# A change to a kernel

A Trainium2 kernel in raw Bass. Each change is traced through the code before it is run; then its result is given, and at the end why.

## The inputs

From the reference program:

~~~python
kernel_name = 'mk_flamingo_gated_d2_seqx_r8_10b4d6'
~~~

The reference program's inputs, by name, type and shape:

~~~text
x: float32 [4, 256, 256]
ctx_1024: float32 [4, 1601, 128]
mask_BxS2_bf1: bool [4, 1601]
g_xattn: float32 [2]
g_ffn: float32 [2]
L0_xattn_Wq: float32 [256, 256]
L0_xattn_bq: float32 [256]
L0_xattn_Wk: float32 [128, 256]
L0_xattn_bk: float32 [256]
L0_xattn_Wv: float32 [128, 256]
L0_xattn_bv: float32 [256]
L0_xattn_Wkv_dca: float32 [128, 512]
L0_xattn_bkv_dca: float32 [512]
L0_xattn_qn_w: float32 [16]
L0_xattn_qn_b: float32 [16]
L0_xattn_kn_w: float32 [16]
L0_xattn_kn_b: float32 [16]
L0_xattn_kn_dca_w: float32 [16]
L0_xattn_kn_dca_b: float32 [16]
L0_xattn_Wo: float32 [256, 256]
L0_xattn_bo: float32 [256]
L0_ffn_sw1: float32 [128, 256]
L0_ffn_swg: float32 [128, 256]
L0_ffn_sw2: float32 [256, 128]
L0_ffn_rw1: float32 [16, 128, 64]
L0_ffn_rwg: float32 [16, 128, 64]
L0_ffn_rw2: float32 [16, 64, 128]
L0_ffn_Wg: float32 [16, 256]
L0_ffn_Wdown: float32 [64, 256]
L0_ffn_Wup: float32 [256, 64]
L0_ffn_biases: float32 [16]
L1_xattn_Wq: float32 [256, 2048]
L1_xattn_Wk: float32 [128, 1024]
L1_xattn_Wv: float32 [128, 1024]
L1_xattn_Wo: float32 [2048, 256]
L1_ffn_W_up: float32 [1024, 256]
L1_ffn_W_gate: float32 [1024, 256]
L1_ffn_W_down: float32 [256, 1024]
~~~

## The kernel

This version passes the check below. Parts that the changes do not touch are left out, as marked.

~~~python
from contextlib import ExitStack
import concourse.bass as bass
from concourse import mybir
F32 = mybir.dt.float32
BF16 = mybir.dt.bfloat16
U8 = mybir.dt.uint8
ALU = mybir.AluOpType
ACT = mybir.ActivationFunctionType
AX = mybir.AxisListType
B, S, D, KD = 4, 256, 256, 128
PR0 = [1, 1, 1, 2]
FOLD0 = 4
WST = 2
LEAD = 17
S2, NDCA = 1601, 16
NMAIN = S2 - NDCA
NKT = 13
TAIL = S2 - 12 * 128
TMAIN = NMAIN - 12 * 128
H = 16
NT = B * S // 128
E = 16
SCALE1 = 1.0 / float(128.0 ** 0.5)
NEG = 1e30
INS = ["x", "ctxT", "ctxk", "mrow", "mcol", "mtail", "gates", "wk0", "wv0", "wo0", "bo0", "prm",
       "sw1T", "swgT", "sw2T", "rw1T", "rwgT", "rw2T", "WgT", "WdT", "WuT", "bias_e",
       "wqT1", "wkT1", "wvT1", "wo1", "wup", "wgate", "wdown", "ident", "seld", "rsel"]
class Lane:
    def __init__(self, eng, sem):
        self.eng, self.sem, self.n, self.seen = eng, sem, 0, {}
    def wait(self, *after):
        for t in after:
            if t is None:
                continue
            if isinstance(t, list):
                self.wait(*t)
                continue
            sem, v = t
            if self.seen.get(id(sem), 0) < v:
                self.seen[id(sem)] = v
                self.eng.wait_ge(sem, v)
    def do(self, f, *after, sig=True):
        self.wait(*after)
        ins = f()
        if not sig:
            return None
        self.n += 1
        ins.then_inc(self.sem, 1)
        return (self.sem, self.n)
    def last(self):
        return (self.sem, self.n) if self.n else None
def program(nc, a, out):
    root = ExitStack()
    with root:
        def sem(name):
            return root.enter_context(nc.semaphore(name))
        engines = (("pe", nc.tensor), ("dve", nc.vector), ("act", nc.scalar), ("pool", nc.gpsimd), ("sp", nc.sync))
        pe, dve, act, pool, sp = (Lane(e, sem("s_" + n)) for n, e in engines)
        V, T, A, G = nc.vector, nc.tensor, nc.scalar, nc.gpsimd
        nd = [0]
        arena = root.enter_context(nc.sbuf_tensor("arena", [128, 207 * 256], F32))
        class Region:
            def __init__(self, lo, hi=207 * 1024):
                self.at, self.hi = lo, hi
        keep = Region(0)
        def sb(name, shape, dt=F32, region=keep):
            n = 1
            for v in shape[1:]:
                n *= v
            size = (n * {F32: 4, BF16: 2, U8: 1}[dt] + 63) // 64 * 64
            lo = region.at
            region.at += size
            assert region.at <= region.hi, (name, region.at, region.hi)
            t_ = arena[0:shape[0], lo // 4:(lo + size) // 4]
            if dt != F32:
                t_ = t_.bitcast(dt)
            t_ = t_[:, 0:n]
            if len(shape) > 2:
                ax = "abcde"[:len(shape) - 1]
                t_ = t_.rearrange(f"p ({' '.join(ax)}) -> p {' '.join(ax)}", **dict(zip(ax, shape[1:])))
            return t_
        def load(dst, src, *after, lane=None):
            nd[0] += 1
            s = sem(f"d{nd[0]}")
            lane = lane or sp
            lane.wait(*after)
            eng = nc.sync if lane is sp else nc.gpsimd
            eng.dma_start(dst, src).then_inc(s, 16)
            return (s, 16)
        class Counted:
            def __init__(self, name):
                self.s, self.n = sem(name), 0
            def start(self, dst, src, *after):
                sp.wait(*after)
                self.n += 16
                nc.sync.dma_start(dst, src).then_inc(self.s, 16)
                return (self.s, self.n)
        def mm(out_, lhsT, rhs, *after, start=True, stop=True, sig=True):
            return pe.do(lambda: T.matmul(out_, lhsT, rhs, start=start, stop=stop, skip_group_check=True),
                         *after, sig=sig)
        def tp(out_, in_, idn, *after, sig=True):
            return pe.do(lambda: T.transpose(out_, in_, idn), *after, sig=sig)
        def barrier():
            ts = [l.last() for l in (pe, dve, act, pool)]
            for l in (pe, dve, act, pool, sp):
                l.wait(ts)
        BK = [root.enter_context(nc.psum_tensor(f"BK{i}", [128, 512], F32)) for i in range(8)]
        BANKS = [b_[:, :] for b_ in BK]
        MB = [BK[4], BK[5]]
        MI = BK[7]
        MBf = [None, None]
        x_sb = sb("x_sb", [128, NT, D])
        idn = sb("idn", [128, 128])
# ... lines 114 to 125 left out
        def ln_batch(b, hold, key, done):
            sl = slice(2 * b, 2 * b + 2)
            t = None
            for i in (2 * b, 2 * b + 1):
                t1 = dve.do(lambda: V.bn_stats(bns[:, i, :], x_sb[:, i, :]), x_tok[i], xnf[0])
                t = dve.do(lambda: V.bn_aggr(mv[:, i, :], bns[:, i, :]), t1)
            t = act.do(lambda: A.activation(rsq[:, sl], mv[:, sl, 1], ACT.Sqrt, bias=cst[:, 0:1]), t, t_c0)
            yield
            tr = dve.do(lambda: V.reciprocal(rst[:, sl], rsq[:, sl]), t)
            for k, i in enumerate((2 * b, 2 * b + 1)):
                t = dve.do(lambda: V.tensor_scalar(xn[:, k, :], x_sb[:, i, :], mv[:, i, 0:1], rst[:, i:i + 1],
                                                   ALU.subtract, ALU.mult), tr, xnf[0])
            yield
            for k in range(2):
                for c in range(2):
                    j = 2 * c + k
                    t1 = tp(BK[7][:, 128 * j:128 * j + 128], xn[:, k, 128 * c:128 * c + 128], idn[:, :], t, hold[key],
                            t_id, sig=(k + c == 2))
            xnf[0] = t1
            hold[key] = done[b] = act.do(lambda: A.copy(xnT[:, :, 256 * b:256 * b + 256],
                                                        BK[7][:, :].rearrange("p (c n) -> p c n", c=2)), t1)
            yield
        KB = 1024
# ... lines 149 to 164 left out
        Q = sb("Q", [128, 2, 8, 512], BF16, L0b)
# ... lines 166 to 173 left out
        NP = 6
# ... lines 175 to 180 left out
        on = sb("on", [128, 16, 16], F32, L0a)
# ... lines 182 to 202 left out
        for lo, hi in ((0, 2), (2, 7)):
            wk3 = wk[:, lo:hi, :].rearrange("p a (h d) -> p (a h) d", d=16)
            ws = wsum[:, 16 * lo:16 * hi]
            t = dve.do(lambda: V.tensor_reduce(ws, wk3, AX.X, ALU.add), t_wk)
            t_wkc.append(dve.do(lambda: V.scalar_tensor_tensor(
                out=wk3, in0=ws.unsqueeze(2).to_broadcast([128, 16 * (hi - lo), 16]), scalar=-1.0 / 16, in1=wk3,
                op0=ALU.mult, op1=ALU.add), t))
        t_rsb = act.do(lambda: A.copy(rsb[:, :, :, :].rearrange("p a b n -> p (a b) n"), rsf), t_rs)
        t_va = []
        for i in range(2):
            t_va.append(pool.do(lambda: G.memset(va[:, i, 0:12, :, 16:17], 1.0)))
            t = pool.do(lambda: G.memset(va[:, i, 12, :, :], 0.0))
            t_va.append(pool.do(lambda: G.memset(va[0:TMAIN, i, 12, :, 16:17], 1.0), t))
        t_q0 = pool.do(lambda: G.memset(Q[:, :, :, :], 0.0))
        t_ss = pool.do(lambda: G.memset(ss[:, :, :], 16.0))
        t_pv0 = dve.do(lambda: V.memset(BK[6][:, :], 0.0))
        t_vone = []
        for i in range(2):
            t_vone.append(dve.do(lambda: V.tensor_scalar(vd[0:TAIL, i, :, 16:17], va[0:TAIL, i, 0, :, 16:17],
                                                         prm[0:TAIL, 8:9], None, ALU.mult), t_va, t_prm))
        lnx = {}
        def grp(ap):
            return ap.rearrange("p (h d) -> p h d", d=16)
        fr = {"bank": {7: None}, "X": [None, None], "xi": 0, "bi": 0, "sq": [t_rsb, t_rsb], "si": 0, "kt": None, "qt": None,
              "kc": None, "kcq": None, "ss": t_ss, "kst": [None, None], "va": [None, None], "Q": [None, None],
              "ctx": [None, None], "PV": t_pv0}
        ktok, qtok, vtok, rowtok0 = {}, {}, {}, {}
        def prep(b, banks):
# ... lines 231 to 233 left out
            def bank():
                i = banks[fr["bi"] % len(banks)]
                fr["bi"] += 1
                return i, BK[i], fr["bank"].get(i)
            def stats(lo, hi, n, t):
                k = fr["si"] % 2
                fr["si"] += 1
                s4 = sq[0:n, 4 * k:4 * k + hi - lo, :]
                t1 = act.do(lambda: A.activation(s4, kc[0:n, lo:hi, :], ACT.Square), t, fr["sq"][k])
                yield
                if b == 0:
                    fr["sq"][k] = dve.do(lambda: V.tensor_reduce(
                        ss[0:n, lo:hi, :], s4.rearrange("p k (h d) -> p k h d", d=16), AX.X, ALU.add), t1, fr["ss"])
                    return fr["sq"][k]
                sv = s4.rearrange("p k (h d) -> p (k h) d", d=16)
                for w in (8, 4, 2):
                    t1 = pool.do(lambda: G.tensor_tensor(sv[:, :, 0:w], sv[:, :, 0:w], sv[:, :, w:2 * w], ALU.add), t1)
                fr["sq"][k] = pool.do(lambda: G.tensor_tensor(
                    ss[0:n, lo:hi, :].rearrange("p k h -> p (k h)").unsqueeze(2), sv[:, :, 0:1], sv[:, :, 1:2], ALU.add),
                    t1, fr["ss"])
                return fr["sq"][k]
            def queries():
                yield from ln_batch(b, fr["bank"], 7, lnx)
                for t2 in range(2):
                    i, bk, bf_ = bank()
                    tok = b * S + t2 * 128
                    mm(bk[:, 0:256], xnT[:, 0, tok:tok + 128], wk[:, 2, :], bf_, lnx[b], t_wkc[1], start=True, stop=False, sig=False)
                    t = mm(bk[:, 0:256], xnT[:, 1, tok:tok + 128], wk[:, 3, :], start=False, stop=True)
                    fr["bank"][i] = t = dve.do(lambda: V.tensor_tensor(kc[:, 14 + t2, :], bk[:, 0:256], wk[:, 6, :],
                                                                       ALU.add), t, fr["kcq"])
                    tq0.append(t)
                    yield
            st, tq0 = [], []
# ... lines 267 to 307 left out
            def scaled(lo, hi, n):
                v = kc[0:n, lo:hi, :].rearrange("p k (h d) -> p (k h) d", d=16)
                eng, ob = (pool, G) if b else (dve, V)
                return eng.do(lambda: ob.tensor_tensor(
                    v, v, ss[0:n, lo:hi, :].rearrange("p k h -> p (k h)").unsqueeze(2)
                    .to_broadcast([n, (hi - lo) * 16, 16]), ALU.mult), t_r)
# ... lines 314 to 317 left out
            def scale_out(bk, i, fill, n, wcol):
                k = fr["xi"] % 2
                fr["xi"] += 1
                fr["bank"][i] = tx = act.do(lambda: A.activation(
                    Xt[:, k, 0:n], bk, ACT.Identity, scale=prm[:, wcol:wcol + 1], bias=prm[:, wcol + 1:wcol + 2]), fill,
                    t_prm, fr["X"][k])
                return k, n, tx
            def split(x_, hi, lo, after):
                k, n, tx = x_
                th = dve.do(lambda: V.tensor_copy(hi, Xt[:, k, 0:n]), tx, after)
                eng, ob = (pool, G) if n > 100 and b else (dve, V)
                fr["X"][k] = eng.do(lambda: ob.tensor_tensor(lo, Xt[:, k, 0:n], hi, ALU.subtract), th)
                return fr["X"][k]
# ... lines 331 to 401 left out
        rowd = [nc.dram_tensor(f"rowd{i}", (16, 128), BF16, kind="Internal").ap() for i in range(2)]
# ... lines 403 to 493 left out
        def out0(b, qd, tpv):
            fr["PV"] = t = act.do(lambda: A.copy(oT[:, :], BK[6][:, :]), tpv, oTf[0])
            yield
            MI_ = BK[7]
# ... lines 498 to 532 left out
            yield
        def chain(*gens):
            for g in gens:
                if g is not None:
                    yield from g
# ... lines 538 to 579 left out
        def router_parts(l_rw):
            old = [pe.last(), act.last(), dve.last()]
            t_rh = pool.do(lambda: G.tensor_copy(rwh[:, :, :], rwf[:, :, :]), *l_rw, old)
            return t_rh, pool.do(lambda: G.tensor_tensor(rwl[:, :, :], rwf[:, :, :], rwh[:, :, :], ALU.subtract), t_rh)
        preps = {0: prep(0, [0, 1, 2, 3, 7])}
        def need(b, p):
            while (b, p) not in ktok:
                next(preps[b])
        LAG0 = 2
        NS0 = 16 * NKT
        mxs = chain(*[max0(g // 4, g % 4, need) for g in range(16)])
        og, nmx, ln0 = iter(()), [0], {}
        def maxima(half):
            while nmx[0] * 26 < (2 * (s_ + LEAD) + half) * 29:
                next(mxs, None)
                nmx[0] += 1
        for s_ in range(-LEAD, NS0 + LAG0):
            kt = s_ % 13
            b, qd = s_ // 52, (s_ // 13) % 4
            if s_ >= 0 and s_ < NS0:
                while (b, qd) not in rowtok0:
                    next(mxs)
                    nmx[0] += 1
                if kt == 0 and qd == 0:
                    for _ in preps[b]:
                        pass
                    if b == B - 1:
                        lf = moe_loads(fr["kst"][0], fr["ctx"][0])
# ... lines 608 to 611 left out
                for _ in range(PR0[s_ % 4]):
                    if b + 1 < B:
                        next(preps[b + 1], None)
            elif s_ < 0:
                next(preps[0], None)
                next(preps[0], None)
            maxima(1)
            if LAG0 <= s_:
                t = value0(s_ - LAG0, lambda: maxima(2))
                sv = s_ - LAG0
                if sv % 13 == 12:
                    for _ in og:
                        pass
                    bv, qv = sv // 52, (sv // 13) % 4
                    og = chain(out0(bv, qv, t), ln_batch(bv, fr["bank"], 7, ln0) if qv == 3 else None)
                    next(og)
                else:
                    next(og, None)
            maxima(2)
        for _ in og:
            pass
        barrier()
        l_w1, l_wd, l_wg, l_be, l_am, l_rw, l_sel, l_r2, l_w2, l_wu = lf
        bf = [None] * 8
        M1 = sb("M1", [128, 2, H, 128], F32, MN)
        N1 = sb("N1", [128, H, D], F32, MN)
        cth = sb("cth", [128, B, S2], BF16, CT)
        ctl = sb("ctl", [128, B, S2], BF16, CT)
        wq1 = sb("wq1", [128, H, D], F32, W1)
# ... lines 641 to 651 left out
        def fold(hs):
            for h in hs:
                for dt in range(2):
                    mm(BANKS[7][:, 128 * dt:128 * dt + 128], wq1[:, h, 128 * dt:128 * dt + 128], wk1[:, h // 2, :], l_wq,
                       l_wk, bf[7], sig=False)
                t = mm(BANKS[7][:, 256:512], wv1[:, h // 2, :], wo1[:, h, :], l_wv, l_wo)
                act.do(lambda: A.copy(M1[:, :, h, :], BANKS[7][:, 0:256].rearrange("p (c n) -> p c n", c=2)), t)
                bf[7] = act.do(lambda: A.copy(N1[:, h, :], BANKS[7][:, 256:512]))
                yield
        def context():
            t_ct = {}
            lc = {0: load(ctf[0], a["ctxT"][0])}
            for b in range(B):
                if b + 1 < B:
                    lc[b + 1] = load(ctf[(b + 1) % 2], a["ctxT"][b + 1], t_ct.get(b - 1), t_rl)
                for _ in range(4):
                    yield
                th = dve.do(lambda: V.tensor_copy(cth[:, b, :], ctf[b % 2]), lc[b])
                t_ct[b] = pool.do(lambda: G.tensor_tensor(ctl[:, b, :], ctf[b % 2], cth[:, b, :], ALU.subtract), th)
                yield
        t_sel = dve.do(lambda: V.tensor_copy(sel[:, :, :], seF[:, 0:E].unsqueeze(2).to_broadcast([128, E, 128])), l_sel)
        for i in range(NT):
            for c in range(2):
                t = mm(BANKS[6][:, 16 * i:16 * i + 16], xnT[:, c, 128 * i:128 * i + 128], wg_[:, c, :], l_wg, ln0[i // 2],
                       start=(c == 0), stop=(c == 1), sig=(c == 1 and i == NT - 1))
        lg = BANKS[6][:, 0:NT * E].rearrange("p (t e) -> p t e", e=E)
        tpr = act.do(lambda: A.activation(pr[:, :, :], lg, ACT.Sigmoid), t)
# ... lines 679 to 681 left out
        t = dve.do(lambda: V.tensor_tensor(pb[:, :, :], pr[:, :, :], be[:, :].unsqueeze(1).to_broadcast([128, NT, E]),
                                           ALU.add), tpr, l_be)
        side = fold(range(H))
        t8 = [dve.do(lambda: V.max(m8[:, i, :], pb[:, i, :]), t) for i in range(NT)]
        HX = {"rr": [None, None], "hh": [None] * 3}
        t_xl, t_hs, xlf = [None, None], [None, None], None
        for ch in range(2):
# ... lines 689 to 701 left out
            t_xl[ch] = xlf = dve.do(lambda: V.scalar_tensor_tensor(
                out=xl[:, ch, :], in0=xlH[:, :], scalar=amk[:, 9:10], in1=xlX[:, :], op0=ALU.mult, op1=ALU.add), t, l_am)
            bf[kb] = t1 = dve.do(lambda: V.tensor_tensor(tt_[:, ch, :], BANKS[kb], r2[:, ch, :], ALU.mult), tr, tm)
            t_hs[ch] = HX["rr"][ch] = pool.do(lambda: G.tensor_tensor(hsh[:, ch, :], tt_[:, ch, :], r2[:, ch, :],
                                                                      ALU.mult), t1, t_rl)
            if ch == 0:
                t9 = [dve.do(lambda: V.match_replace(pw[:, i, :], m8[:, i, :], pb[:, i, :], -3e38), t8[i])
                      for i in range(NT)]
                t = dve.do(lambda: V.tensor_tensor(pb[:, :, :], pb[:, :, :], pw[:, :, :], ALU.not_equal), t9[-1])
                t = dve.do(lambda: V.tensor_tensor(pr[:, :, :], pb[:, :, :], pr[:, :, :], ALU.mult), t)
                t = dve.do(lambda: V.tensor_reduce(sm[:, :], pr[:, :, :], AX.X, ALU.add), t)
                t = dve.do(lambda: V.reciprocal(smr[:, :], sm[:, :]), t)
                t_pw = dve.do(lambda: V.scalar_tensor_tensor(out=pw[:, :, :], in0=pr[:, :, :], scalar=2.5,
                                                             in1=smr[:, :].unsqueeze(2).to_broadcast([128, NT, E]),
                                                             op0=ALU.mult, op1=ALU.mult), t)
        for _ in range(FOLD0):
            next(side)
        t1 = dve.do(lambda: V.tensor_copy(hb[:, 0, :, :], pw[:, :, :]), t_pw)
        t = dve.do(lambda: V.tensor_copy(pw3[:, :, 0, :], hb[:, 0, :, :]), t1)
        t = dve.do(lambda: V.tensor_tensor(pw[:, :, :], pw[:, :, :], pw3[:, :, 0, :], ALU.subtract), t)
        t = dve.do(lambda: V.tensor_copy(hb[:, 1, :, :], pw[:, :, :]), t)
        t = dve.do(lambda: V.tensor_copy(pw3[:, :, 1, :], hb[:, 1, :, :]), t)
        t = dve.do(lambda: V.tensor_tensor(pw3[:, :, 2, :], pw[:, :, :], pw3[:, :, 1, :], ALU.subtract), t)
        t_wT = [None, None]
        for half in range(2):
            for i in range(4):
                tk = 4 * half + i
                tt = tp(BK[6][0:64, 128 * i:128 * i + 128], pw3[:, tk, :, :].rearrange("p a e -> p (a e)"), idn[:, :],
                        t, t_z3, bf[6], sig=(i == 3))
            bf[6] = t_wT[half] = act.do(lambda: A.copy(wT[0:64, 512 * half:512 * half + 512], BK[6][0:64, :]), tt, t_wz)
        ln1, t_ac = {}, [None, None]
        def up(e, ch):
            k = e % 2
            g1, g2, g3 = 3 * k, 3 * k + 1, 3 * k + 2
            for m, gb in ((1, g2), (0, g1)):
                mm(BANKS[gb], rwh[:, m, 128 * e:128 * e + 128], xl[:, ch, :], t_xl[ch], t_rh, bf[gb], start=True,
                   stop=False, sig=False)
                t = mm(BANKS[gb], rwl[:, m, 128 * e:128 * e + 128], xl[:, ch, :], t_rl, start=False, stop=True)
                if m == 1:
                    tg_ = t
            tb = mm(BANKS[g3], sel[:, e, :], wT[:, 512 * ch:512 * ch + 512], t_sel, t_wT[ch], t_wz, bf[g3])
            bf[g2] = t1 = act.do(lambda: A.activation(rr[:, k, :], BANKS[g2], ACT.Relu), tg_, HX["rr"][k])
            t2 = act.do(lambda: A.activation(r2[:, k, :], rr[:, k, :], ACT.Square), t1)
            bf[g1] = HX["rr"][k] = t3 = dve.do(lambda: V.tensor_tensor(tt_[:, k, :], BANKS[g1], r2[:, k, :], ALU.mult),
                                               t2, t)
            s3 = (16 * ch + e) % 3
            bf[g3] = t4 = dve.do(lambda: V.tensor_tensor(hh[:, s3, :], BANKS[g3], tt_[:, k, :], ALU.mult), t3, tb,
                                 HX["hh"][s3])
            return t4
        def tail(ch, banks):
            for i in range(4):
                bk, off = banks[i]
                o = BANKS[bk][:, off:off + 256]
                mm(o, hsh[:, ch, 128 * i:128 * i + 128], w2[:, :], t_hs[ch], l_w2, bf[bk], start=True, stop=False,
                   sig=False)
                t = mm(o, xlX[0:64, 128 * i:128 * i + 128], wu_[0:64, :], t_ac[ch], l_wu, start=False, stop=True)
                tk = 4 * ch + i
                bf[bk] = x_tok[tk] = dve.do(lambda: V.scalar_tensor_tensor(
                    out=x_sb[:, tk, :], in0=o, scalar=tg[:, 2:3], in1=x_sb[:, tk, :], op0=ALU.mult, op1=ALU.add),
                    t, x_tok[tk])
                yield
            HX["acc"] = t
        hist0, ctx_side = [], context()
        for s_ in range(2 * E + 2):
            if s_ < 2 * E:
                hist0.append(up(s_ % E, s_ // E))
            if s_ >= 2:
                p, k = s_ - 2, (s_ - 2) % 3
                HX["hh"][k] = mm(BANKS[6][0:64, :], rw2[:, p % E, :], hh[:, k, :], hist0[p], l_r2, bf[6],
                                 start=(p % E == 0), stop=(p % E == E - 1))
                if p % E == E - 1:
# ... lines 773 to 775 left out
                    if ch == 0:
                        side = chain(side, tail(0, [(7, 0), (7, 256)] * 2), ln_batch(0, bf, 7, ln1),
                                     ln_batch(1, bf, 7, ln1))
            next(side, None)
            next(ctx_side, None)
        for _ in chain(side, ctx_side, tail(1, [(i, 0) for i in range(4)])):
            pass
        barrier()
        CK, L1 = Region(80 * KB, 107 * KB), Region(107 * KB)
# ... lines 785 to 798 left out
        def values(b):
            lk = [load(ckf[:, 0:12, :], a["ctxk"][b, 0:1536, :].rearrange("(k p) d -> p k d", p=128), l_ck.get(b - 1)),
                  load(ckf[0:TAIL, 12, :], a["ctxk"][b, 1536:S2, :])]
            yield
            tk = []
            for m, lo, hi in ((128, 0, 6), (128, 6, 12), (TAIL, 12, 13)):
                th = act.do(lambda: A.copy(ckh[0:m, b, lo:hi, :], ckf[0:m, lo:hi, :]), lk)
                tk.append(pool.do(lambda: G.tensor_tensor(ckl[0:m, b, lo:hi, :], ckf[0:m, lo:hi, :],
                                                          ckh[0:m, b, lo:hi, :], ALU.subtract), th))
                yield
            l_ck[b] = tk
            yield
        ones = sb("ones", [128, 128], F32, L1)
        onb = sb("onb", [128, 128], BF16, L1)
        mrw = sb("mrw", [128, 2, 512], BF16, L1)
        mng = sb("mng", [4, 2, 128], BF16, L1)
        qh = sb("qh", [128, 3, 512], BF16, L1)
        ql = sb("ql", [128, 3, 512], BF16, L1)
        junk = sb("junk", [128, 512], BF16, L1)
        mtl = sb("mtl", [128, 4, TAIL], F32, L1)
        mp1 = sb("mp1", [128, 4, 4], F32, L1)
        mm1 = sb("mm1", [128, 4], F32, L1)
        NR = 4
        P1 = [sb(f"P1_{i}", [128, 512], F32, L1) for i in range(NR)]
        Ph = [sb(f"Ph_{i}", [128, 512], BF16, L1) for i in range(NR)]
        Pl = [sb(f"Pl_{i}", [128, 512], BF16, L1) for i in range(NR)]
        acc = sb("acc", [128, 2, 512], F32, L1)
        dn = sb("dn", [128, 8], F32, L1)
        dg = sb("dg", [128, 4, 128], F32, L1)
        rc = sb("rc", [128, 512], F32, L1)
        oN = sb("oN", [128, H, S], F32, L1)
        tw = [sb(f"tw{i}", [128, 2048], BF16, L1) for i in range(3)]
        wr = sb("wr", [128, 2048], F32, L1)
        qa = sb("qa", [128, 1024], F32, L1)
        qb_ = sb("qb_", [128, 1024], F32, L1)
        asum = sb("asum", [128, 3], F32, L1)
        sc = sb("sc", [128, 3], F32, L1)
        hs_ = sb("hs_", [128, 3, 2], F32, L1)
        on1 = sb("on1", [128, 128], F32, L1)
        t_o1 = pool.do(lambda: G.memset(on1[:, :], 1.0 / (1024 * 256)))
        t_tw = []
        def ternary():
            for i, name in enumerate(("wup", "wgate", "wdown")):
                lw = load(wr[:, :], a[name], t_tw[-1:])
                yield
                t = dve.do(lambda: V.tensor_reduce(asum[:, i:i + 1], wr[:, :], AX.X, ALU.add,
                                                   apply_absolute_value=True), lw)
                yield
                t = mm(PJ[:, 0:1], on1[:, :], asum[:, i:i + 1], t, t_o1, PJf[0])
                PJf[0] = t = dve.do(lambda: V.tensor_scalar(sc[:, i:i + 1], PJ[:, 0:1], 1e-8, None, ALU.add), t)
                t1 = dve.do(lambda: V.tensor_scalar(hs_[:, i, 0:1], sc[:, i:i + 1], 0.5, None, ALU.mult), t)
                t2 = dve.do(lambda: V.tensor_scalar(hs_[:, i, 1:2], sc[:, i:i + 1], -0.5, None, ALU.mult), t)
                yield
                for c in range(2):
                    w_ = slice(1024 * c, 1024 * c + 1024)
                    tp_ = t_tw[-1:]
                    t3 = dve.do(lambda: V.tensor_scalar(qa[:, :], wr[:, w_], hs_[:, i, 0:1], None, ALU.is_gt), t1, tp_)
                    yield
                    t4 = dve.do(lambda: V.tensor_scalar(qb_[:, :], wr[:, w_], hs_[:, i, 1:2], None, ALU.is_lt), t2, tp_)
                    t_tw.append(pool.do(lambda: G.tensor_tensor(tw[i][:, w_], qa[:, :], qb_[:, :], ALU.subtract), t3,
                                        t4))
                    yield
        t_on = pool.do(lambda: G.memset(ones[:, :], 1.0))
        t_ob = pool.do(lambda: G.memset(onb[:, :], 1.0))
        t_mr0 = pool.do(lambda: G.memset(mrw[:, :, :], 0.0))
        S1, PV1, DN1, PJ = [BANKS[0], BANKS[1]], [BANKS[2], BANKS[3]], BANKS[6], BANKS[7]
        S1f, PV1f, DN1f, PJf = [None, None], [None, None], [None], [None]
        MBf = [None, None]
        mask_tok = {}
        l_m8 = [load(mb8[:, :], a["mrow"][0].partition_broadcast(128))]
        mask_free = [None]
        NG = B * 8
        qf = [None] * 3
        qt1 = {}
        row1 = [Counted("s_r1a"), Counted("s_r1b")]
        mrf = [None, None]
        mngf = [None, None]
        rowtok = {}
        def mask_load(b):
            mask_tok[b] = dve.do(lambda: V.tensor_scalar(mbc[:, :], mb8[:, :], 1.0, NEG, ALU.subtract, ALU.mult),
                                 l_m8[0], mask_free[0])
            if b + 1 < B:
                l_m8[0] = load(mb8[:, :], a["mrow"][b + 1].partition_broadcast(128), mask_tok[b])
        def qproj(g):
            b, r = g // 8, g % 3
            for j in range(2):
                h = 2 * (g % 8) + j
                for dt in range(2):
                    t = mm(PJ[:, 256 * j:256 * j + 256], M1[:, dt, h, :], xnT[:, dt, S * b:S * b + S], PJf[0],
                           ln1[b],
                           start=(dt == 0), stop=(dt == 1), sig=(dt == 1))
                yield
            t1 = act.do(lambda: A.copy(qh[:, r, :], PJ), t, qf[r])
            PJf[0] = t2 = dve.do(lambda: V.tensor_tensor(ql[:, r, :], PJ, qh[:, r, :], ALU.subtract), t1)
            qt1[g] = t2
            yield
        mpc = [None]
        jk = [None]
        def max1(g):
            b, r, par = g // 8, g % 3, g % 2
            if g % 8 == 0:
                mask_load(b)
            last = None
            for u in range(4):
                lhs = qh[:, r, 128 * u:128 * u + 128]
                for c in range(3):
                    i = mi[0] % 2
                    mi[0] += 1
                    t = mm(MB[i][:, :], lhs, cth[:, b, 512 * c:512 * c + 512], MBf[i], qt1[g])
                    last = MBf[i] = dve.do(lambda u=u, c=c, i=i: V.tensor_tensor_reduce(
                        out=junk[:, :], in0=MB[i][:, :], in1=mbc[:, 512 * c:512 * c + 512], scale=1.0,
                        scalar=-3e38, op0=ALU.add, op1=ALU.max, accum_out=mp1[:, u, c:c + 1]), t, mask_tok[b], mpc[0],
                        jk[0])
                    jk[0] = last
                    yield
            i = mi[0] % 2
            mi[0] += 1
            for u in range(4):
                t = mm(MB[i][:, TAIL * u:TAIL * u + TAIL], qh[:, r, 128 * u:128 * u + 128], cth[:, b, 1536:S2], MBf[i],
                       sig=(u == 3))
            MBf[i] = t = dve.do(lambda: V.tensor_tensor(
                mtl[:, :, :], MB[i][:, 0:4 * TAIL].rearrange("p (u n) -> p u n", u=4),
                mbc[:, 1536:S2].unsqueeze(1).to_broadcast([128, 4, TAIL]), ALU.add), t)
            t = dve.do(lambda: V.tensor_reduce(mp1[:, :, 3], mtl[:, :, :], AX.X, ALU.max), t)
            mask_free[0] = t
            mpc[0] = t = dve.do(lambda: V.tensor_reduce(mm1[:, :], mp1[:, :, :], AX.X, ALU.max), t, last)
            yield
            t = tp(PJ[0:4, 0:128], mm1[:, :], idn[:, :], t, PJf[0])
            PJf[0] = t = dve.do(lambda: V.tensor_scalar(mng[:, par, :], PJ[0:4, 0:128], -1e20, -1.0, ALU.max, ALU.mult), t,
                                mngf[par])
            yield
            mngf[par] = tw_ = bnc[par].start(rowd[par][0:4, :], mng[:, par, :], t)
            rowtok[g] = row1[par].start(mrw[0:1, par, :], rowd[par][0:4, :].rearrange("(o u) n -> o (u n)", o=1), tw_,
                                        mrf[par], t_mr0)
            yield
        p1f = [None] * NR
        phf = [None] * NR
        LAG = 3
        accf = [None, None]
        p1c = [0]
        rcf = [None]
        MR = [2, 2, 2, 2, 1, 1, 1, 1, 1, 1, 1, 2, 2]
        def scores1(g, kt):
            b, r, par = g // 8, g % 3, g % 2
            n = 128 if kt < 12 else TAIL
            i = stc[0] % 2
            stc[0] += 1
            ks = slice(128 * kt, 128 * kt + n)
            o = S1[i][0:n, :]
            mm(o, cth[:, b, ks], qh[:, r, :], S1f[i], qt1[g], start=True, stop=False, sig=False)
            mm(o, cth[:, b, ks], ql[:, r, :], start=False, stop=False, sig=False)
            mm(o, ctl[:, b, ks], qh[:, r, :], start=False, stop=False, sig=False)
            t = mm(o, onb[:, 0:n], mrw[:, par, :], rowtok[g], start=False, stop=True)
            if kt == NKT - 1:
                qf[r] = mrf[par] = t
            k = p1c[0] % NR
            p1c[0] += 1
            S1f[i] = te = act.do(lambda: A.activation(
                P1[k][0:n, :], o, ACT.Exp, scale=SCALE1, bias=mcb[0:n, b, kt:kt + 1]), t, p1f[k])
            th = act.do(lambda: A.copy(Ph[k][0:n, :], P1[k][0:n, :]), te, phf[k])
            if kt == 1:
                k0, te0 = hist[-1][0], hist[-1][3]
                accd[g] = hist[-1][4] = pool.do(lambda: G.tensor_tensor(acc[:, par, :], P1[k0][:, :], P1[k][:, :],
                                                                        ALU.add), te, te0, accf[par])
            elif kt > 1:
                accd[g] = pool.do(lambda: G.tensor_tensor(acc[0:n, par, :], acc[0:n, par, :], P1[k][0:n, :], ALU.add),
                                  te, accd[g])
            hist.append([k, n, th, te, accd.get(g)])
        def rest1(s_):
            k, n, th, te, tad = hist[s_]
            if s_ % 13 in (2, 5, 8, 11):
                tl = pool.do(lambda: G.tensor_tensor(Pl[k][0:n, :], P1[k][0:n, :], Ph[k][0:n, :], ALU.subtract), th,
                             phf[k])
            else:
                tl = dve.do(lambda: V.tensor_tensor(Pl[k][0:n, :], P1[k][0:n, :], Ph[k][0:n, :], ALU.subtract), th,
                            phf[k])
            hist[s_][2] = tl
            p1f[k] = [tl, tad]
        def value1(s_):
            g, kp = s_ // NKT, s_ % NKT
            b, par = g // 8, g % 2
            k, n, tl, te, _ = hist[s_]
            mm(PV1[par], ckh[0:n, b, kp, :], Ph[k][0:n, :], tl, l_ck[b], PV1f[par], start=(kp == 0), stop=False,
               sig=False)
            mm(PV1[par], ckl[0:n, b, kp, :], Ph[k][0:n, :], start=False, stop=False, sig=False)
            phf[k] = pvt[g] = mm(PV1[par], ckh[0:n, b, kp, :], Pl[k][0:n, :], start=False, stop=(kp == NKT - 1))
# ... lines 985 to 987 left out
        def out1(g):
            b, par = g // 8, g % 2
            ta = accd[g]
            for u in range(4):
                t = mm(DN1[:, 128 * u:128 * u + 128], acc[:, par, 128 * u:128 * u + 128], ones[:, :], ta, DN1f[0],
                       sig=(u == 3))
            accf[par] = t
            t = dve.do(lambda: V.tensor_scalar(dn[:, 0:4], DN1.rearrange("p (u n) -> p u n", u=4)[:, :, 0], 1e-30, None,
                                               ALU.max), t)
            DN1f[0] = t
            t = dve.do(lambda: V.reciprocal(dn[:, 4:8], dn[:, 0:4]), t)
            t = pool.do(lambda: G.tensor_tensor(dg[:, :, :], idn[:, :].unsqueeze(1).to_broadcast([128, 4, 128]),
                                                dn[:, 4:8].unsqueeze(2).to_broadcast([128, 4, 128]), ALU.mult), t, dgf[0])
            yield
            yield
            dgf[0] = t = mm(DN1, ones[:, :], dg[:, :, :].rearrange("p u n -> p (u n)"), t, DN1f[0])
            DN1f[0] = t = act.do(lambda: A.copy(rc[:, :], DN1), t, rcf[0])
            yield
            h = 2 * (g % 8)
            PV1f[par] = rcf[0] = t = dve.do(lambda: V.tensor_tensor(
                oN[:, h:h + 2, :].rearrange("p h n -> p (h n)"), PV1[par], rc[:, :], ALU.mult), t, pvt[g], oNf[0])
            yield
            if g % 8 < 7:
                return
            for t2 in range(2):
                for h in range(H):
                    tt = mm(PJ[:, 0:256], oN[:, h, 128 * t2:128 * t2 + 128], N1[:, h, :], t, PJf[0], start=(h == 0),
                            stop=(h == H - 1), sig=(h == H - 1))
                i = 2 * b + t2
                PJf[0] = x_tok[i] = dve.do(lambda: V.scalar_tensor_tensor(
                    out=x_sb[:, i, :], in0=PJ[:, 0:256], scalar=tg[:, 1:2], in1=x_sb[:, i, :], op0=ALU.mult,
                    op1=ALU.add), tt, x_tok[i])
                yield
            oNf[0] = tt
        for g in range(2):
            for _ in qproj(g):
                pass
        for _ in chain(values(0), max1(0)):
            pass
        ln2 = {}
        bg = chain(values(1), ln_batch(2, PJf, 0, ln1), ln_batch(3, PJf, 0, ln1), values(2), values(3), ternary())
        NS = NG * NKT
        mg = og = iter(())
        for s_ in range(NS + LAG + 1):
            g, kt = s_ // NKT, s_ % NKT
            if kt == 0:
                for _ in mg:
                    pass
                mg = chain(max1(g + 1) if g + 1 < NG else None, qproj(g + 2) if g + 2 < NG else None)
            if kt == LAG + 2 and s_ > NKT:
                for _ in og:
                    pass
                og = chain(out1(g - 1), ln_batch((g - 1) // 8, PJf, 0, ln2) if g % 8 == 0 else None)
            if s_ < NS:
                scores1(g, kt)
            if 1 <= s_ <= NS:
                rest1(s_ - 1)
            for _ in range(MR[kt]):
                next(mg, None)
            if kt > LAG + 1:
                next(og, None)
            if kt % 4 == 1:
                next(bg, None)
            if LAG <= s_ < NS + LAG:
                value1(s_ - LAG)
        for _ in og:
            pass
        for _ in chain(out1(NG - 1), bg):
            pass
        barrier()
        F1 = Region(base, 107 * KB)
        xh = sb("xh", [128, 2, 2, 512], BF16, F1)
        xlo = sb("xlo", [128, 2, 2, 512], BF16, F1)
        NF = 3
        sg = sb("sg", [128, NF, 512], F32, F1)
        u1 = sb("u1", [128, NF, 512], F32, F1)
        hf = sb("hf", [128, NF, 512], F32, F1)
        hhi = sb("hhi", [128, 2, 8, 512], BF16, F1)
        hlo = sb("hlo", [128, 2, 8, 512], BF16, F1)
        fin = sb("fin", [128, NT, D], F32, F1)
        gs = sb("gs", [128, 1], F32, F1)
        bf = [None] * 8
        t_gs = dve.do(lambda: V.tensor_tensor(gs[:, :], tg[:, 3:4], sc[:, 2:3], ALU.mult))
        up = tw[0][:, :].rearrange("p (c e) -> p c e", c=2)
        ga = tw[1][:, :].rearrange("p (c e) -> p c e", c=2)
        dw = tw[2][:, :].rearrange("p (e d) -> p e d", e=8)
        outd = out.rearrange("b (t p) d -> p b t d", p=128)
        stores, t_x2, t_h2, f1f = [], {}, {}, [[None, None] for _ in range(NF)]
        def halves(ch):
            tok = slice(512 * ch, 512 * ch + 512)
            t = act.do(lambda: A.copy(xh[:, ch, :, :], xnT[:, :, tok]), ln2[2 * ch], ln2[2 * ch + 1])
            t_x2[ch] = t, dve.do(lambda: V.tensor_tensor(xlo[:, ch, :, :], xnT[:, :, tok], xh[:, ch, :, :],
                                                         ALU.subtract), t)
            yield
        def hidden(ch, e, k):
            b0, b1 = 2 * k, 2 * k + 1
            es = slice(128 * e, 128 * e + 128)
            for w, bk in ((up, b0), (ga, b1)):
                for x_, tx, c, s0, s1 in ((xh, 0, 0, True, False), (xh, 0, 1, False, False), (xlo, 1, 0, False, False),
                                          (xlo, 1, 1, False, True)):
                    t = mm(BANKS[bk], w[:, c, es], x_[:, ch, c, :], t_x2[ch][tx], bf[bk], start=s0, stop=s1, sig=s1)
                if w is up:
                    tu = t
            t1 = act.do(lambda: A.activation(sg[:, k, :], BANKS[b0], ACT.Sigmoid, scale=sc[:, 0:1]), tu, f1f[k][0])
            bf[b0] = t2 = dve.do(lambda: V.scalar_tensor_tensor(
                out=u1[:, k, :], in0=BANKS[b0], scalar=sc[:, 0:1], in1=sg[:, k, :], op0=ALU.mult, op1=ALU.mult), t1)
            bf[b1] = f1f[k][0] = t3 = dve.do(lambda: V.scalar_tensor_tensor(
                out=hf[:, k, :], in0=BANKS[b1], scalar=sc[:, 1:2], in1=u1[:, k, :], op0=ALU.mult, op1=ALU.mult),
                t2, t, f1f[k][1])
            t4 = act.do(lambda: A.copy(hhi[:, ch, e, :], hf[:, k, :]), t3)
            eng, ob = (pool, G) if e < 6 else (dve, V)
            f1f[k][1] = t5 = eng.do(lambda: ob.tensor_tensor(hlo[:, ch, e, :], hf[:, k, :], hhi[:, ch, e, :],
                                                             ALU.subtract), t4)
            t_h2.setdefault(ch, []).append(t5)
        def project(ch, banks):
            for i in range(4):
                bk, off = banks[i]
                tk = 4 * ch + i
                o = BANKS[bk][:, off:off + 256]
                for e in range(8):
                    for part in (hhi, hlo):
                        t = mm(o, part[:, ch, e, 128 * i:128 * i + 128], dw[:, e, :], t_h2[ch][e], bf[bk],
                               start=(e == 0 and part is hhi), stop=(e == 7 and part is hlo),
                               sig=(e == 7 and part is hlo))
                bf[bk] = tf = dve.do(lambda: V.scalar_tensor_tensor(
                    out=fin[:, tk, :], in0=o, scalar=gs[:, 0:1], in1=x_sb[:, tk, :], op0=ALU.mult, op1=ALU.add), t, t_gs)
                if i % 2:
                    stores.append(load(outd[:, tk // 2, :, :], fin[:, tk - 1:tk + 1, :], tf))
                yield
        side = chain(ln_batch(B - 1, bf, 7, ln2), halves(1))
        next(side)
        for _ in halves(0):
            pass
        next(side)
        for n in range(16):
            ch, e = n // 8, n % 8
            if n == 8:
                for _ in side:
                    pass
                side = project(0, [(6, 0), (7, 0)] * 2)
            hidden(ch, e, n % NF)
            if n in (1, 2, 3, 10, 12, 14):
                next(side, None)
        for _ in chain(side, project(1, [(6, 0), (7, 0), (0, 0), (1, 0)])):
            pass
        sp.wait(stores)
        barrier()
def layout(i):
    import numpy as np
    def f(n):
        return np.asarray(i[n])
    def kt(w, c=2):
        return w.reshape(c, 128, -1).transpose(1, 0, 2)
    z, o = np.zeros, np.ones
    g = "L0_xattn_"
    wm = np.concatenate([f(g + "Wk"), f(g + "Wv")], 1).reshape(128, 16, 2, 16)
    bm = np.concatenate([f(g + "bk"), f(g + "bv")], 0).reshape(16, 2, 16)
    wd, bd = f(g + "Wkv_dca"), f(g + "bkv_dca")
    bc = lambda v: np.broadcast_to(v.reshape(1, 1, 256), (128, 1, 256))
    wk0 = np.concatenate([wm[:, :, 0].reshape(128, 1, 256), wd[:, None, 0:256], kt(f(g + "Wq")),
                          bc(bm[:, 0]), bc(bd[0:256]), bc(f(g + "bq"))], 1)
    wv0 = np.concatenate([wm[:, :, 1].reshape(128, 1, 256), wd[:, None, 256:512], bc(bm[:, 1]), bc(bd[256:512])], 1)
    def col(w):
        return np.tile(w, 8)
    fz = z(128, np.float32)
    om, od = fz.copy(), fz.copy()
    om[[48, 112]] = 1
    od[[49, 113]] = 1
    rsel = z((128, 4, 4, 128), np.float32)
    for p in range(4):
        for r in range(2):
# ... lines 1159 to 1193 left out
    }
    return {k: np.ascontiguousarray(v) for k, v in out.items()}
def kernel(**inputs):
    import concourse.bacc as _bacc
# ... lines 1198 to 1202 left out
    for name in INS:
        v = laid[name]
        arrays[f"in_{name}"] = v
        aps[name] = nc.dram_tensor(f"in_{name}", v.shape, _mybir.dt.from_np(v.dtype), kind="ExternalInput").ap()
    out = nc.dram_tensor("out_0", (4, 256, 256), _mybir.dt.float32, kind="ExternalOutput").ap()
    program(nc, aps, out)
    r = _run(nc, [arrays], core_ids=[0])
    return r.results[0]["out_0"]
~~~

## The check

Each version is built for the chip and then run in the instruction-level simulator with its race detector on. The run must end, and the outputs must be finite and agree with the reference within bounds. A version can fail by a data race, a semaphore race, a deadlock, NaN or inf, wrong values, a read of memory that it has not written, or a refusal by the build. The simulator fills memory that was never written with NaN and refuses most reads of bytes that still belong to an earlier tile. The race detector takes semaphore waits and drains, with what follows from them, as order. Queue order serves between TensorE's matmuls and transposes, except in the row-tile case below; on another engine it does not order a compute instruction's write after an earlier compute instruction's read, whatever the distance. It also counts as data races, when nothing orders them, two engines on one PSUM bank and 32-partition quadrant, reads included; two matmuls from different row tiles of one tiling mode into one bank and quadrant; and two Pool instructions in which different Q7 cores both read or both write the same 16 partitions, the cores being counted from each operand's start partition. A wait on an engine's compute instruction covers its earlier compute instructions. Most reads of SBUF or PSUM bytes last written under another tensor's name are refused, padding included.

## Change 1, to the kernel above

~~~diff
--- before.py
+++ after.py
@@ -12,6 +12,10 @@
 FOLD0 = 4
 WST = 2
 LEAD = 17
+MW = 1
+QW = 2
+LEAD1 = 6
+ITEMS1 = 15 + MW + QW
 S2, NDCA = 1601, 16
 NMAIN = S2 - NDCA
 NKT = 13
@@ -832,6 +836,7 @@
         qa = sb("qa", [128, 1024], F32, L1)
         qb_ = sb("qb_", [128, 1024], F32, L1)
         asum = sb("asum", [128, 3], F32, L1)
+        as4 = sb("as4", [128, 4], F32, L1)
         sc = sb("sc", [128, 3], F32, L1)
         hs_ = sb("hs_", [128, 3, 2], F32, L1)
         on1 = sb("on1", [128, 128], F32, L1)
@@ -841,8 +846,11 @@
             for i, name in enumerate(("wup", "wgate", "wdown")):
                 lw = load(wr[:, :], a[name], t_tw[-1:])
                 yield
-                t = dve.do(lambda: V.tensor_reduce(asum[:, i:i + 1], wr[:, :], AX.X, ALU.add,
-                                                   apply_absolute_value=True), lw)
+                for q in range(4):
+                    t = dve.do(lambda: V.tensor_reduce(as4[:, q:q + 1], wr[:, 512 * q:512 * q + 512], AX.X, ALU.add,
+                                                       apply_absolute_value=True), lw)
+                    yield
+                t = dve.do(lambda: V.tensor_reduce(asum[:, i:i + 1], as4[:, :], AX.X, ALU.add), t)
                 yield
                 t = mm(PJ[:, 0:1], on1[:, :], asum[:, i:i + 1], t, t_o1, PJf[0])
                 PJf[0] = t = dve.do(lambda: V.tensor_scalar(sc[:, i:i + 1], PJ[:, 0:1], 1e-8, None, ALU.add), t)
@@ -869,7 +877,7 @@
         mask_free = [None]
         NG = B * 8
         qf = [None] * 3
-        qt1 = {}
+        qt1, qt1h = {}, {}
         row1 = [Counted("s_r1a"), Counted("s_r1b")]
         mrf = [None, None]
         mngf = [None, None]
@@ -887,11 +895,11 @@
                     t = mm(PJ[:, 256 * j:256 * j + 256], M1[:, dt, h, :], xnT[:, dt, S * b:S * b + S], PJf[0],
                            ln1[b],
                            start=(dt == 0), stop=(dt == 1), sig=(dt == 1))
-                yield
             t1 = act.do(lambda: A.copy(qh[:, r, :], PJ), t, qf[r])
             PJf[0] = t2 = dve.do(lambda: V.tensor_tensor(ql[:, r, :], PJ, qh[:, r, :], ALU.subtract), t1)
-            qt1[g] = t2
-            yield
+            qt1[g], qt1h[g] = t2, t1
+            for _ in range(QW):
+                yield
         mpc = [None]
         jk = [None]
         def max1(g):
@@ -904,7 +912,7 @@
                 for c in range(3):
                     i = mi[0] % 2
                     mi[0] += 1
-                    t = mm(MB[i][:, :], lhs, cth[:, b, 512 * c:512 * c + 512], MBf[i], qt1[g])
+                    t = mm(MB[i][:, :], lhs, cth[:, b, 512 * c:512 * c + 512], MBf[i], qt1h[g])
                     last = MBf[i] = dve.do(lambda u=u, c=c, i=i: V.tensor_tensor_reduce(
                         out=junk[:, :], in0=MB[i][:, :], in1=mbc[:, 512 * c:512 * c + 512], scale=1.0,
                         scalar=-3e38, op0=ALU.add, op1=ALU.max, accum_out=mp1[:, u, c:c + 1]), t, mask_tok[b], mpc[0],
@@ -923,6 +931,8 @@
             mask_free[0] = t
             mpc[0] = t = dve.do(lambda: V.tensor_reduce(mm1[:, :], mp1[:, :, :], AX.X, ALU.max), t, last)
             yield
+            for _ in range(MW):
+                yield
             t = tp(PJ[0:4, 0:128], mm1[:, :], idn[:, :], t, PJf[0])
             PJf[0] = t = dve.do(lambda: V.tensor_scalar(mng[:, par, :], PJ[0:4, 0:128], -1e20, -1.0, ALU.max, ALU.mult), t,
                                 mngf[par])
@@ -937,7 +947,6 @@
         accf = [None, None]
         p1c = [0]
         rcf = [None]
-        MR = [2, 2, 2, 2, 1, 1, 1, 1, 1, 1, 1, 2, 2]
         def scores1(g, kt):
             b, r, par = g // 8, g % 3, g % 2
             n = 128 if kt < 12 else TAIL
@@ -1027,13 +1036,17 @@
         ln2 = {}
         bg = chain(values(1), ln_batch(2, PJf, 0, ln1), ln_batch(3, PJf, 0, ln1), values(2), values(3), ternary())
         NS = NG * NKT
-        mg = og = iter(())
+        og, nm1 = iter(()), [0]
+        mgs = chain(*[gen(g + n) for g in range(NG) for gen, n in ((max1, 1), (qproj, 2)) if g + n < NG])
+        def maxima1(half):
+            while nm1[0] * 26 < (2 * (s_ + LEAD1) + half) * ITEMS1:
+                next(mgs, None)
+                nm1[0] += 1
         for s_ in range(NS + LAG + 1):
             g, kt = s_ // NKT, s_ % NKT
-            if kt == 0:
-                for _ in mg:
-                    pass
-                mg = chain(max1(g + 1) if g + 1 < NG else None, qproj(g + 2) if g + 2 < NG else None)
+            while g < NG and g not in rowtok:
+                next(mgs)
+                nm1[0] += 1
             if kt == LAG + 2 and s_ > NKT:
                 for _ in og:
                     pass
@@ -1042,14 +1055,14 @@
                 scores1(g, kt)
             if 1 <= s_ <= NS:
                 rest1(s_ - 1)
-            for _ in range(MR[kt]):
-                next(mg, None)
+            maxima1(1)
             if kt > LAG + 1:
                 next(og, None)
             if kt % 4 == 1:
                 next(bg, None)
             if LAG <= s_ < NS + LAG:
                 value1(s_ - LAG)
+            maxima1(2)
         for _ in og:
             pass
         for _ in chain(out1(NG - 1), bg):
@@ -1089,11 +1102,18 @@
                 if w is up:
                     tu = t
             t1 = act.do(lambda: A.activation(sg[:, k, :], BANKS[b0], ACT.Sigmoid, scale=sc[:, 0:1]), tu, f1f[k][0])
+            rest()
             bf[b0] = t2 = dve.do(lambda: V.scalar_tensor_tensor(
                 out=u1[:, k, :], in0=BANKS[b0], scalar=sc[:, 0:1], in1=sg[:, k, :], op0=ALU.mult, op1=ALU.mult), t1)
             bf[b1] = f1f[k][0] = t3 = dve.do(lambda: V.scalar_tensor_tensor(
                 out=hf[:, k, :], in0=BANKS[b1], scalar=sc[:, 1:2], in1=u1[:, k, :], op0=ALU.mult, op1=ALU.mult),
                 t2, t, f1f[k][1])
+            late.append((ch, e, k, t3))
+        late = []
+        def rest():
+            if not late:
+                return
+            ch, e, k, t3 = late.pop()
             t4 = act.do(lambda: A.copy(hhi[:, ch, e, :], hf[:, k, :]), t3)
             eng, ob = (pool, G) if e < 6 else (dve, V)
             f1f[k][1] = t5 = eng.do(lambda: ob.tensor_tensor(hlo[:, ch, e, :], hf[:, k, :], hhi[:, ch, e, :],
@@ -1115,9 +1135,9 @@
                     stores.append(load(outd[:, tk // 2, :, :], fin[:, tk - 1:tk + 1, :], tf))
                 yield
         side = chain(ln_batch(B - 1, bf, 7, ln2), halves(1))
-        next(side)
         for _ in halves(0):
             pass
+        next(side)
         next(side)
         for n in range(16):
             ch, e = n // 8, n % 8
@@ -1128,6 +1148,7 @@
             hidden(ch, e, n % NF)
             if n in (1, 2, 3, 10, 12, 14):
                 next(side, None)
+        rest()
         for _ in chain(side, project(1, [(6, 0), (7, 0), (0, 0), (1, 0)])):
             pass
         sp.wait(stores)
~~~

### Trace

1. Hunks in order.
 - Constants MW=1, QW=2, LEAD1=6, ITEMS1=18.
 - New SBUF tile `as4` [128,4] in L1.
 - `ternary`: one 2048-wide reduce becomes four 512-wide ones into `as4`, then a reduce into `asum`.
 - `qproj`: yields between the halves of PJ (BK7) go; `qt1h` (ACT token) is added; QW yields at the end.
 - `max1`: its matmuls wait on `qt1h[g]`; MW extra yield before the transpose into PJ.
 - `MR` and the per-group drain go; one chain `mgs` is paced by `maxima1`.
 - `hidden`: the hhi/hlo half moves to `rest()`, one call later.
 - `halves(0)` moves before the first `next(side)`; a last `rest()` is added.

2. `as4` space. It takes 64 bytes. Part of the L1 allocations is left out (lines 785 to 798), so the total cannot be formed; the growth is one padding unit.

3. `as4` ordering. The four writes go to separate columns, each after `lw`. The reduce into `asum` waits `t`, the token of q=3, which covers q=0..2 on DVE. Does the next i overwrite `as4` before the old read ended? Its q=0 waits the new `lw`. That load waits `t_tw[-1:]`, a Pool op that waited t3 and t4; t3 waited t1, which waited the `sc` op, which waited the matmul, which waited the `asum` reduce. The chain closes it. All four columns are written before the read, and the operands are SBUF fp32 with a free-axis reduce, legal on VectorE. The sum order changes by rounding only.

4. `bg` length. `ternary` has 1+4+1+1+4 = 11 yields per matrix, 33 in all. Ahead of it come 5+3+3+5+5 = 21. The loop gives three nexts per group, 96 in total, so `bg` ends inside the loop, and `chain(out1(NG - 1), bg)` would drain it anyway. `ln1[2]` and `ln1[3]` arrive by the 11th next, in group 3; `qproj(16)` needs `ln1[2]` in group 14.

5. `mgs` count. `max1` yields 12 + 1 + MW 1 + 1 + 1 = 16, `qproj` 2: together 18 = ITEMS1. `max1(g+1)` takes nexts 18g+1 to 18g+16, and next 18g+17 issues the whole of `qproj(g+2)`.

6. Can `qproj(g+2)` be issued before `qf` holds the right token? Its slot r = (g+2)%3 = (g-1)%3 was last read by `scores1(g-1, ·)`, and `qf[r]` is set at s_ = 13g-1. Next 18g+17 runs once (18g+16)*26 < (2(s_+6)+half)*18. With half 2 that is s_+7 > 13g+11.56, so s_ = 13g+5. First trip g=0: s_=5, slot 2, never used, `qf[2]` None. g=1: s_=18, slot 0, and `scores1(0,12)` was issued at 12. Middle g=14: s_=187, `scores1(13,12)` at 181. Last g=29: s_=382, with slot 1 freed at 376. The token is always present. `ql` is written on DVE after t1, and t1 waited `qf[r]`, so it inherits the order. `max1(g-1)` matmuls precede those scores on PE.

7. Does the lead break `mrw[par]`? `max1(g+1)` reaches `rowtok[g+1]` at next 18g+16. Condition: (18g+15)*26 < ..., giving s_+7 > 13g+10.83, s_ = 13g+4. The last reader of the slot is `scores1(g-1,12)`, at 13g-1, which set `mrf[par]`. The row DMA waits it. First trip: `max1(1)` uses par 1, never used. The forced `while g < NG and g not in rowtok` finds the row already there at each group start, so it never pulls items ahead.

8. `rowd[par]` and the counted semaphores: the write for g+1 waits the DVE op of `mng`, which waits the transpose on PE. That transpose is issued around s_ = 13g+3, behind `scores1(g-1,·)`, where PE had waited `rowtok[g-1]`, the end of the earlier read of `rowd[par]`. Increments on each semaphore therefore do not overlap. `mng` itself is guarded by `mngf[par]`.

9. The weaker wait in `max1`. Its matmuls read `qh` and `cth` only. `qh` is complete at the ACT copy t1, which is `qt1h`. `ql` is not read there, and `scores1` still waits `qt1[g]`. Outputs go to BK4 and BK5 under `MBf[i]`. `qt1h[g]` exists: `qproj(0)` and `qproj(1)` run first, and `qproj(g)` is 18(g-2)+17, ahead of `max1(g)`.

10. PJ sharing. Users are `qproj`, the `max1` transpose, `ternary`, `ln_batch` with hold PJf, and the tail of `out1`. Each writes and queues its reads without a yield between, and each starts with `PJf[0]`. `qproj` ends with `PJf[0] = t2`, and t2 waits t1, so both readers are covered. The start flag of j=1 clears bits of the bank only, as the Trainium skill's PSUM page states, and j=0 is finished by then.

11. MW yield: `mm1`, `mp1` and `mtl` belong to the one sequential `mgs`, so nothing runs on them in the gap. The next `mm1` write follows DVE's `mng` op, which waited the transpose. `mtl` is covered by `mpc[0]`. `mbc` for the next batch, written from kt 7 of an earlier group, waits `mask_free[0]`; only `max1` reads it.

12. `xnT`: `ln_batch` for ln2 rewrites batch b through ACT after a PE transpose that sits behind every `qproj` of batch b.

13. Deferred `rest()`. At n, `sg` is queued, then hhi/hlo of n-1, then u1 and hf of n. Slot k returns at n+3; hf there waits `f1f[k][1]`, set for n inside call n+1. So t5 is present, and it waited t4: both readers of hf are covered. `sg` waits `f1f[k][0]` = t3 of n-3, which follows its reader t2; u1 gets the same order through t1. The first call finds `late` empty, and each call pops exactly one.

14. `t_h2`: order of append stays e = 0..7. `project(0)` first runs at n=10; the entry for n=7 was made in call 8. `project(1)` starts after the last `rest()`, so `t_h2[1][7]` exists. hhi and hlo slots are unique. Banks 0 and 1 are taken under `bf[0]`, `bf[1]`, set by n=15 (k=0).

15. `halves(0)` first: it needs `ln2[0]` and `ln2[1]`, made in groups 9 and 17. It reads `xnT` columns 0:512, while the side `ln_batch(3)` writes 768:1024. `halves(1)` still runs at n=2, before n=8.

16. Deadlock: every wait names a token of an instruction issued earlier in program order, `rest()` and `mgs` included, so no cycle can form.

17. Weighing: no fault was found. The riskiest access is the earlier `qproj(g+2)` write of `qh`; it is closed by `qf[r] = mrf[par] = t` being issued six steps before. Residual risk is in unseen lines and in rounding of the ternary scale. The forecast is a pass.

Verdict before the run: it passes the check (chance of passing: 91 in 100).

### Result

The version passed the check.

## Why change 1 passed

A near version failed with a data race:

~~~text
RaceCondition: Single-core race (core 0)
WRITE(arena) without proper synchronization with prior op READ(arena) which is PE instruction #3466, but this WRITE is only synchronized with PE instructions through #3451. The current op is SDMA packets on HWDGE queue of SP (qSPDynamicHW) engines 0 (#107 on engine 0).
Prior Instruction I-9945 :  PE Matmult out=[dt.float32@BK0_set:[[512, 65], [1, 512]]] in=[dt.bfloat16@arena_set+62752:[[105984, 128], [1, 512]], dt.bfloat16@arena_set+62624:[[105984, 128], [1, 65]]] start_tensor_calc=False stop_tensor_calc=True tile_size=(128, 128) tile_position=(0, 0)  update:S[s_pe]++1
[cut]
~~~

From that version to this one:

~~~diff
--- before.py
+++ after.py
@@ -15,6 +15,6 @@
 MW = 1
 QW = 2
-LEAD1 = 5
-ITEMS1 = 20
+LEAD1 = 6
+ITEMS1 = 15 + MW + QW
 S2, NDCA = 1601, 16
 NMAIN = S2 - NDCA
~~~

The lookahead could most easily have broken the reuse of `mrw[par]`. Its DMA waits on `mrf[par]`, read when `max1` issues. So `scores1(g-1,12)`, which sets it, must be issued before `max1(g+1)` starts that DMA. A trip of `mgs` has 16 + 2 = 18 yields, and `ITEMS1 = 15 + MW + QW` is 18, so pace and length agree. The row load falls at s_ = 13g+4, the last reader at 13g-1, in every group.

The near version had `ITEMS1 = 20` with 18 real items and `LEAD1 = 5`. There the row load comes at the first s_ above 11.7g+3.75, so the lead grows. At g=4 it is still 51 against 51, with `scores1` first in the iteration; at g=5 it is 63, before `scores1(4,12)` at 64. `mrf[0]` then still holds an older token. The message fits: an SP DMA write, and a 65-partition matmul into BK0, which is the kt=12 one reading `onb` and `mrw`. It was ordered only through PE #3451, not #3466. That this is group 4 is likely; the message does not name the group.

The deciding rule comes from the code (a wait covers only a token already recorded) and from the message, which demands that order. A chip run is not run; the DMA could overwrite a row still being read.

The trace in hindsight. Step 7 decided it, with step 5's count of 18: "The last reader of the slot is `scores1(g-1,12)`, at 13g-1", five steps before the load. Step 6 holds for `qh`, six steps.

Step 4 is false in "96 in total": the loop runs to s_ = 419, and s_ = 417 has kt = 1, so it is 97. Step 8 is false in "around s_ = 13g+3": next 18g+15 needs s_ above 13g+3.11, so 13g+4. Neither touches the conclusion.

Step 2's space total rested on left-out lines. The pass settles that doubt and the rounding of the ternary scale, in the simulator.

To carry over. When a paced lookahead replaces a drain per group, count the generator's yields against the pace constant, and check in early, middle and late groups that the last reader of each reused slot is issued, and its token recorded, before the refill is issued.
